# A change to a kernel

A Trainium2 kernel in raw Bass. Each change is traced through the code before it is run; then its result is given, and at the end why.

## The inputs

From the reference program:

~~~python
kernel_name = 'mk_seq_preln_d1_jaxref_r8_167e5a'
~~~

The reference program's inputs, by name, type and shape:

~~~text
L0_attn_x: float32 [2, 1024, 128]
L0_attn_Wq: float32 [128, 128]
L0_attn_bq: float32 [128]
L0_attn_Wk: float32 [128, 128]
L0_attn_bk: float32 [128]
L0_attn_Wv: float32 [128, 128]
L0_attn_bv: float32 [128]
L0_attn_Wo: float32 [128, 128]
L0_attn_bo: float32 [128]
L0_attn_rel_emb: float32 [32, 16]
L0_ffn_router_w: float32 [8, 128]
L0_ffn_router_b: float32 [8]
L0_ffn_w1: float32 [8, 128, 512]
L0_ffn_b1: float32 [8, 512]
L0_ffn_w2: float32 [8, 512, 128]
L0_ffn_b2: float32 [8, 128]
L0_ffn_gamma: float32 [128]
L0_ffn_beta: float32 [128]
~~~

## The kernel

This version passes the check below. Parts that the changes do not touch are left out, as marked.

~~~python
from contextlib import ExitStack
import numpy as np
import concourse.bass as bass
from concourse import mybir
F32 = mybir.dt.float32
BF16 = mybir.dt.bfloat16
FP16 = mybir.dt.float16
ALU = mybir.AluOpType
ACT = mybir.ActivationFunctionType
AX = mybir.AxisListType
B, N, D, H, HD = 2, 1024, 128, 16, 8
F = 512
NBUCKET, MAXDIST = 32, 128
SCALE = float(HD) ** -0.5
EPS = 1e-5
TILES = B * N // 128
TPB = N // 128
HG = 4
GPB = H // HG
G = B * GPB
NPART = 3
ROWS = NPART * NPART * HD
KS = ROWS
MROW = ROWS
KST = MROW + 2
IC = 512
NEG = -1.0e30
BSC = 64.0
LSC = 2048.0
MASK16 = -60000.0
BW = 384
NEARU = 240
XC = BW // 128
STEPS = [(ic, jb) for ic in range(N // IC) for jb in range(4 * (ic + 1))]
NSTEP = len(STEPS)
FIRST_STEP = {ic: STEPS.index((ic, 0)) for ic in range(N // IC)}
def step_cols(ic, jb):
    off = max(0, jb * 128 - ic * IC)
    return off, IC - off
def s_units():
    out = []
    for ib in range(TPB):
        if ib >= 2:
            w = (ib - 1) * 128
            pieces = [(0, min(w, 512), 0)] + ([(512, w - 512, 1)] if w > 512 else [])
            for j0, pw, piece in pieces:
                nh = min(HG, 512 // pw)
                for h0 in range(0, HG, nh):
                    out.append(("far", ib, list(range(h0, h0 + nh)), j0, pw, piece))
        nh = HG if ib == 0 else 2
        for h0 in range(0, HG, nh):
            out.append(("near", ib, list(range(h0, h0 + nh))))
        if ib == 3:
            split0 = len(out) - 1
    out.insert(split0 + 4, ("m", 0))
    out.append(("m", 1))
    return out, split0
UNITS, SPLIT0 = s_units()
NU = len(UNITS)
NSM = 3
SPLIT = {SPLIT0: 0, NU - 2: 1}
assert NU % NSM == 0
NEAR0, NEAR1 = 176, 240
def near_cols(ic, jb):
    i0 = ic * IC + step_cols(ic, jb)[0]
    out = []
    for c, n in enumerate((NEAR0, NEAR1)):
        end = min(jb * 128 + n, (ic + 1) * IC)
        if end > i0:
            out.append((c, i0 - jb * 128 + 64 - 64 * c, end - i0))
    return out
def unit_cost(u):
    if u[0] == "m":
        return 200
    if u[0] == "far":
        return len(u[2]) * u[4] + 60
    return len(u[2]) * ((128 if u[1] == 0 else 256) + 75)
def places():
    pts, t = [], 0.0
    for s in range(NSTEP):
        ic, jb = STEPS[(s + 1) % NSTEP]
        half = 2 * step_cols(ic, jb)[1] + (640 if near_cols(ic, jb) else 0)
        for pos, cost in enumerate((half, half, 4.2 * step_cols(*STEPS[s])[1])):
            t += cost
            pts.append((t, s, pos))
    costs = [unit_cost(u) for u in UNITS]
    out, own, done = {}, {}, 0.0
    for u in range(NU):
        at = t * (S_START + (S_END - S_START) * done / sum(costs[:-1]))
        if u == NU - 1:
            at = t * M1_AT
        done += costs[u]
        s, pos = next((s, pos) for c, s, pos in pts if c > at % t)
        (own if at >= t else out).setdefault((s, pos), []).append(u)
    return out, own
S_START, S_END, M1_AT = 0.15, 1.03, 1.06
NEXT_UNITS, OWN_UNITS = places()
T_AT = {2: 0, 4: 1}
QK_AT = {5: (0, 0), 6: (0, 1), 7: (1, 0), 8: (1, 1)}
V_AT = {10: 0, 12: 1}
RECIP_AFTER = (6, 14, 22, 30)
OWN0 = 17
def places0():
    own, out = {}, {}
    slots = [(s, pos) for s in range(FIRST_STEP[1] - 1) for pos in range(3)]
    for u in range(OWN0 + 2, NU - 1):
        own.setdefault(slots[(u - OWN0 - 2) * len(slots) // (NU - 3 - OWN0)], []).append(u)
    own[slots[-1]].append(NU - 1)
    out[slots[-1]] = list(range(FIRST0))
    slots = [(s, pos) for s in range(FIRST_STEP[1] - 1, NSTEP) for pos in range(3)]
    for u in range(FIRST0, NEXT0):
        out.setdefault(slots[(u - FIRST0) * len(slots) // (NEXT0 - FIRST0)], []).append(u)
    return out, own
FIRST0 = 6
NEXT0 = min(u for us in OWN_UNITS.values() for u in us)
NEXT_UNITS0, OWN_UNITS0 = places0()
WITHIN = [("y", 0), ("t", 0), ("h0", 0), ("y", 1), ("h1", 0), ("t", 1), ("h2", 0), ("h3", 0),
          ("h0", 1), ("h1", 1)]
WITHIN_AT = {1: 0, 4: 1, 5: 2, 6: 4, 8: 5, 9: 6, 10: 8, 11: 9}
AFTER = [("y", 2), ("o", 0), ("h2", 1), ("h3", 1), ("t", 2), ("o", 1), ("h0", 2), ("h1", 2), ("h2", 2),
# ... lines 121 to 123 left out
LAST_BANK = BANKS2[-1]
assert LAST_BANK == 1
def tasks_at(s):
    if s not in WITHIN_AT:
        return range(0)
    later = [v for k, v in WITHIN_AT.items() if k > s]
    return range(WITHIN_AT[s], min(later) if later else len(WITHIN))
def last_on_bank(n):
    return next((m for m in range(n - 1, -1, -1) if BANKS2[m] == BANKS2[n]), None)
def wait_apart(eng, semaphore, value):
    if not isinstance(value, int):
        value = eng.to_reg(value)
        eng.wait_ge(semaphore, 1)
    eng.wait_ge(semaphore, value)
def build(nc, x, early, late, vectors, table, out):
    ctx = ExitStack()
    with ctx:
        def sb(name, shape, dt=F32):
            return ctx.enter_context(nc.sbuf_tensor(name, shape, dt))
        def sem(name):
            return ctx.enter_context(nc.semaphore(name))
        X = sb("X", [128, TILES, D])
        XN = sb("XN", [128, TILES, D])
        xnT = sb("xnT", [128, B, N])
        QS = sb("QS", [128, B, 2, NPART, N], BF16)
        QA = sb("QA", [128, 2, 2, HG, IC], BF16)
        KA = sb("KA", [128, 2, 2, HG, IC], BF16)
        TT = sb("TT", [128, GPB, HG, NEARU], FP16)
        NBH = sb("NBH", [128, H, 256], BF16)
        VG = sb("VG", [128, TPB, G, HG, 2 * HD])
        PT = sb("PT", [128, 3, HG, IC])
        OT = sb("OT", [128, G, N])
        FM = sb("FM", [128, TPB, HG, 3])
        NM = sb("NM", [128, 2, 16])
        MC = sb("MC", [128, 2, 4, 2, HG], BF16)
        mrow = sb("mrow", [8, 2, IC], BF16)
        junk = sb("junk", [128, NSM, HG, 256], BF16)
        eps = sb("eps", [128, 1])
        idle = sb("idle", [128, IC], BF16)
        idb = sb("idb", [128, 128], BF16)
# ... lines 164 to 185 left out
        U = sb("U", [128, 2, IC])
        Z = sb("Z", [128, 2, IC])
        mhalf = sb("mhalf", [128, 4])
        work = QS[:, :, :, :, :].rearrange("p b q a n -> p (b q a n)").bitcast(F32)
        X1 = work[:, 4 * IC:8 * IC].rearrange("p (t d) -> p t d", d=D)
        T2 = [work[:, 8 * IC:9 * IC], work[:, 9 * IC:10 * IC]] + [
            OT[:, 0:1, c * IC:(c + 1) * IC].rearrange("p o n -> p (o n)") for c in range(2)]
        tT = work[:, 10 * IC:12 * IC].rearrange("p (c n) -> p c n", c=2)
        hid = [work[:, 0:4 * IC],
               KA[:, 0:1, :, :, :].rearrange("p o c h n -> p (o c h n)").bitcast(F32)]
        R = [PT[:, 1, :, :], OT[:, 4:6, :].rearrange("p g (c n) -> p (g c) n", n=IC)]
        TL = OT[:, 6:8, :].rearrange("p g n -> p (g n)").bitcast(FP16)[:, 0:NEARU * H]
        rev = PT[:, 0, :, :].rearrange("p h n -> p (h n)").bitcast(BF16)
        NUM, DEN = XN, xnT
        ps = ctx.enter_context(nc.psum_tensor("ps", [128, 8, 512], F32))
        ST = ps[:, 0:4, :].rearrange("p (b h) n -> p b h n", b=2)
        SM = ps[:, 4:4 + NSM, :]
        OV = ps[:, 7, :]
        qk_d = nc.dram_tensor("qk_scratch", (2, 2, NPART * G, HG * HD, IC), BF16, kind="Internal")
        f16_d = nc.dram_tensor("f16_scratch", (2, BW, H), FP16, kind="Internal")
        fr_d = nc.dram_tensor("fr_scratch", (BW, H), BF16, kind="Internal")
# ... lines 207 to 211 left out
        s_zero = sem("s_zero")
# ... lines 213 to 221 left out
        s_q3 = [[sem(f"s_q3{b}{x}") for x in "qk"] for b in range(B)]
# ... lines 223 to 239 left out
        s_ldqk = [[sem(f"s_ldqk{p}{i}") for i in range(2)] for p in range(2)]
        s_warm = sem("s_warm")
        s_smr = sem("s_smr")
        s_smf = sem("s_smf")
        s_dm = sem("s_dm")
        s_ms = sem("s_ms")
        s_md = [sem(f"s_md{i}") for i in range(2)]
# ... lines 247 to 265 left out
        s_p2 = sem("s_p2")
        e_out = [sem(f"e_out{i}") for i in range(2)]
        block = ctx.enter_context(nc.Block())
        GN = HG * HD * IC
        PN = G * GN
        def load_q(eng, g, p, c):
            for u in range(NPART):
                eng.dma_start(QA[u * NPART * HD:(u + 1) * NPART * HD, p, c, :, :].rearrange("r h n -> r (h n)"),
                              bass.AP(qk_d, g * GN + 2 * c * NPART * PN, [[HG * IC, HD], [PN, NPART], [1, HG * IC]])
                              ).then_inc(s_ldqk[p][c], 16)
        def load_k(eng, g, p, c):
            for u in range(NPART):
                eng.dma_start(KA[u * NPART * HD:(u + 1) * NPART * HD, p, c, :, :].rearrange("r h n -> r (h n)"),
                              bass.AP(qk_d, g * GN + ((2 * c + 1) * NPART + u) * PN,
                                      [[HG * IC, HD], [0, NPART], [1, HG * IC]])).then_inc(s_ldqk[p][c], 16)
        @block.sync
        def _(sp):
            xv = x.rearrange("b (t p) d -> p (b t) d", p=128)
            for k in range(2 * B):
                sp.dma_start(X[:, 4 * k:4 * k + 4, :], xv[:, 4 * k:4 * k + 4, :]).then_inc(s_x[k], 16)
            sp.dma_start(rows[:, :, :], bass.AP(vectors.tensor, 0, [[0, 128], [D, 5], [1, D]])).then_inc(s_rows, 16)
            def store(b, c, qk):
                sp.wait_ge(s_q3[b][qk], c + 1)
                sp.dma_start(bass.AP(qk_d, (2 * c + qk) * NPART * PN + b * GPB * GN, [[IC, 128], [PN, NPART], [1, IC]]),
                             QS[:, b, qk, :, c * IC:(c + 1) * IC]).then_inc(s_qst[b][c], 16)
            def load_half(g, p, c):
                load_q(sp, g, p, c)
                load_k(sp, g, p, c)
            def move_m(p, half, g):
                wait_apart(sp, s_smf, NU * g + (NU - 1 if half else UNITS.index(("m", 0))) + NSM + 1)
                sp.dma_start(QA[MROW:MROW + 2, p, half, :, :], mrow[:, half, :]).then_inc(s_md[half], 16)
            def gather(g, c0, c1, done):
                b, hg = g // GPB, g % GPB
                num = NUM[:, b * TPB:(b + 1) * TPB, :].rearrange("p t d -> p (t d)")
                for h in range(HG):
                    r0 = 32 * hg + HD * h
                    sp.dma_start(DEN[r0:r0 + HD, b, c0:c1], OT[32 * h + HD:32 * h + 2 * HD, g, c0:c1]).then_inc(done, 16)
                for h in range(HG):
                    r0 = 32 * hg + HD * h
                    sp.dma_start(num[r0:r0 + HD, c0:c1], OT[32 * h:32 * h + HD, g, c0:c1]).then_inc(done, 16)
            sp.wait_ge(s_f, 1)
            sp.dma_start(bass.AP(fr_d, 0, [[H, 128], [128 * H, XC], [1, H]]), Fr[:, :, :]).then_inc(s_fst[0], 16)
            sp.wait_ge(s_f, 2)
            for part in range(2):
                sp.dma_start(bass.AP(f16_d, part * BW * H, [[H, 128], [128 * H, XC], [1, H]]),
# ... lines 311 to 329 left out
            def gather_all(g):
                sp.wait_ge(s_ov, 2 + 2 * (g + 1))
                gather(g, 0, N, s_g[g // GPB])
# ... lines 333 to 343 left out
            def second_half(g, p):
                sp.wait_ge(s_str, 2 * NSTEP * (g - 1))
                load_half(g, p, 1)
# ... lines 347 to 358 left out
            for c in range(2):
                sp.wait_ge(s_ov, 2 + 2 * (G - 1) + c + 1)
                gather(G - 1, c * IC, (c + 1) * IC, s_g[2 + c])
            ov = out.rearrange("b (t p) d -> p (b t) d", p=128)
            for c in range(4):
                sp.wait_ge(e_u, c + 1)
                sp.dma_start(ov[:, 4 * c:4 * c + 4, :],
                             U[:, c % 2, :].rearrange("p (t d) -> p t d", t=4)).then_inc(e_out[c % 2], 16)
            sp.wait_ge(e_out[0], 32)
            sp.wait_ge(e_out[1], 32)
        @block.gpsimd
        def _(pool):
            def ones(p):
                nc.gpsimd.memset(KA[64:KST, p, :, :, :].rearrange("p c h n -> p (c h n)"), 1.0).then_inc(s_zero, 1)
            def add_bv(b):
                for half in range(2):
                    pool.wait_ge(s_vc, 2 * b + half + 1)
                    v = VG[:, 4 * half:4 * half + 4, b * GPB:(b + 1) * GPB, :, 0:HD].rearrange("p t g h d -> p t (g h) d")
                    bv = rows[:, 0, :].rearrange("p (o x d) -> p o x d", o=1, d=HD)
                    nc.gpsimd.tensor_tensor(v, v, bv.broadcast_to([128, 4, H, HD]), ALU.add).then_inc(s_v, 1)
            def second_batch_norm(k):
                pool.wait_ge(s_var, k + 1)
                v = tmp4[:, 4 * k:4 * k + 4]
                nc.gpsimd.tensor_scalar(v, mv[:, 4 * k:4 * k + 4, 1], EPS, None, ALU.add).then_inc(s_p1, 1)
                pool.wait_ge(s_p1, 2 * k - 3)
                nc.gpsimd.tensor_tensor(rs[:, 4 * k:4 * k + 4], v, mhalf[:, :], ALU.pow).then_inc(s_p1, 1)
# ... lines 385 to 419 left out
            def own(ins):
                np2[0] += 1
                ins.then_inc(s_p2, 1)
                pool.wait_ge(s_p2, np2[0])
            def rstd(c, dst, ready, done, n):
                pool.wait_ge(ready, n)
                v = tmp4[:, 4 * c:4 * c + 4]
                own(nc.gpsimd.tensor_scalar(v, mv[:, 4 * c:4 * c + 4, 1], EPS, None, ALU.add))
                nc.gpsimd.tensor_tensor(dst[:, 4 * c:4 * c + 4], v, mhalf[:, :], ALU.pow).then_inc(done, 1)
            def add_rows(c):
                pool.wait_ge(e_pe["t"], c + 1)
                t = T2[c].rearrange("p (t d) -> p t d", d=D)
                nc.gpsimd.tensor_tensor(t, t, rows[:, 4:5, :].broadcast_to([128, 4, D]), ALU.add).then_inc(e_tb, 1)
                x1 = X1[:, 4 * c:4 * c + 4, :]
                nc.gpsimd.tensor_tensor(x1, x1, rows[:, 3:4, :].broadcast_to([128, 4, D]), ALU.add).then_inc(e_xb, 1)
# ... lines 435 to 448 left out
        def _(act):
# ... lines 450 to 453 left out
            def turned(b, half):
                act.wait_ge(s_tp, TASK["T", b, half] + 1)
                nc.scalar.copy(xnT[:, b, half * IC:(half + 1) * IC], ps[:, BANK["T", b, half], :]).then_inc(s_xt, 1)
# ... lines 457 to 464 left out
            def copy_v(b):
                for half in range(2):
                    act.wait_ge(s_tp, TASK["V", b, half] + 1)
                    nc.scalar.copy(VG[:, 4 * half:4 * half + 4, b * GPB:(b + 1) * GPB, :, 0:HD].rearrange("p t g h d -> p t (g h) d"),
                                   ps[:, BANK["V", b, half], :].rearrange("p (t x d) -> p t x d", t=4, d=HD)
                                   ).then_inc(s_vc, 1)
            def copy_nbh(i):
                act.wait_ge(s_flip, i + 1)
                nc.scalar.copy(NBH[:, :, 32 * i:32 * i + 32],
                               ps[:, FLIP_BANK[i], :].rearrange("p (c h) -> p h c", h=H)).then_inc(s_nbh, 1)
            def deviation(k):
                act.wait_ge(s_var, k + 1)
                nc.scalar.activation(sd[:, 4 * k:4 * k + 4], mv[:, 4 * k:4 * k + 4, 1], ACT.Sqrt,
                                     bias=eps[:, :]).then_inc(s_sd, 1)
            def copy_tt(hg):
                nc.scalar.copy(TT[:, hg, :, :], TL.rearrange("p (u h) -> p h u", h=H)[:, HG * hg:HG * hg + HG, :]).then_inc(s_tt, 1)
# ... lines 481 to 512 left out
            def exps(g, s):
                off, w = step_cols(*STEPS[s])
                for q in range(2):
                    act.wait_ge(s_str, 2 * NSTEP * g + 2 * s + q + 1)
                    if q == 0:
                        act.wait_ge(s_pv, NSTEP * g + s + 1)
                    nc.scalar.activation(PT[:, s % 3, 2 * q:2 * q + 2, off:off + w],
                                         ST[:, q, :, off:off + w], ACT.Exp).then_inc(s_exp, 1)
            def sums(g, ic):
                act.wait_ge(s_pv, NSTEP * g + 3 + (NSTEP if ic else FIRST_STEP[1]))
                nc.scalar.copy(OT[:, bass.ds(g, 1), ic * IC:(ic + 1) * IC].rearrange("p o n -> p (o n)"),
                               OV[:, :]).then_inc(s_ov, 1)
            def group(g, last=False):
                for s in range(NSTEP):
                    if s + 1 < NSTEP:
                        exps(g, s + 1)
                    elif not last:
                        exps(g + 1, 0)
                    if s == FIRST_STEP[1] - 1:
                        sums(g, 0)
                    if last:
                        for n in tasks_at(s):
                            task(n)
                sums(g, 1)
            def task(n):
                kind, c = TASKS2[n]
                bank = ps[:, BANKS2[n], :]
                if kind == "t":
                    act.wait_ge(e_pe["t"], c + 1)
                    nc.scalar.copy(tT[:, c % 2, :], bank).then_inc(e_tTs, 1)
                elif kind[0] == "h":
                    f = int(kind[1])
                    act.wait_ge(e_pe["h"], h_count(n))
                    nc.scalar.activation(hid[c % 2][:, f * IC:(f + 1) * IC], bank, ACT.Relu,
                                         bias=cols[:, 4 + f:5 + f]).then_inc(e_hs, 1)
            exps(0, 0)
            for r in range(0, G // 2 - 1):
# ... lines 550 to 556 left out
        def _(dve):
            n0 = [0]
            def own(ins):
                n0[0] += 1
                ins.then_inc(s_d0, 1)
                dve.wait_ge(s_d0, n0[0])
# ... lines 563 to 576 left out
            def norm(k):
                dve.wait_ge(s_sd, k + 1)
                own(nc.vector.reciprocal(rs[:, 4 * k:4 * k + 4], sd[:, 4 * k:4 * k + 4]))
                for t in range(4 * k, 4 * k + 4):
                    last = nc.vector.tensor_scalar(XN[:, t, :], X[:, t, :], mv[:, t, 0:1], rs[:, t:t + 1],
                                                   ALU.subtract, ALU.mult)
                last.then_inc(s_xn, 1)
            def split(c, qk):
# ... lines 585 to 588 left out
                R_ = R[0][:, k, :]
# ... lines 590 to 606 left out
            def copy_nbh(i):
                dve.wait_ge(s_flip, i + 1)
                nc.vector.tensor_copy(NBH[:, :, 32 * i:32 * i + 32],
                                      ps[:, FLIP_BANK[i], :].rearrange("p (c h) -> p h c", h=H)).then_inc(s_nbd, 1)
# ... lines 611 to 625 left out
            def unit(g, p, k):
                u = UNITS[k]
                bank = SM[:, k % NSM, :]
                wait_apart(dve, s_smr, NU * g + k + 1)
                if u[0] == "m":
                    half = u[1]
                    nc.vector.tensor_copy(mrow[:, half, :], bank.bitcast(BF16)[0:8, 0:IC]).then_inc(s_smf, 1)
                    return
                ib, heads = u[1], u[2]
                if u[0] == "far":
                    w, piece = u[4], u[5]
                    nc.vector.tensor_reduce(FM[:, ib, heads[0]:heads[-1] + 1, piece],
                                            bank[:, 0:w * len(heads)].rearrange("p (h n) -> p h n", n=w),
                                            AX.X, ALU.max).then_inc(s_smf, 1)
                else:
                    w = 128 if ib == 0 else 256
                    nb = NBH[:, (g % GPB) * HG:(g % GPB + 1) * HG, :]
                    for i, h in enumerate(heads):
                        last = nc.vector.tensor_tensor_reduce(junk[:, k % NSM, i, 0:w], bank[:, i * w:(i + 1) * w],
                                                              nb[:, h, 256 - w:256], 1.0, NEG, ALU.add, ALU.max,
                                                              FM[:, ib, h, 2:3])
                    last.then_inc(s_smf, 1)
                if k in SPLIT:
                    half = SPLIT[k]
                    dve.wait_ge(s_smf, NU * g + k + NSM + 1)
                    fm = FM[:, 4 * half:4 * half + 4, :, :].rearrange("p i h q -> p (i h) q")
                    nm = NM[:, half, :]
                    m0, m1 = (MC[:, half, :, q, :] for q in range(2))
                    v = 4 * g + 2 * half
                    nc.vector.tensor_reduce(nm, fm, AX.X, ALU.max, negate=True).then_inc(s_dm, 1)
                    dve.wait_ge(s_dm, v + 1)
                    nm3 = nm.rearrange("p (i h) -> p i h", h=HG)
                    nc.vector.tensor_copy(m0, nm3).then_inc(s_dm, 1)
                    dve.wait_ge(s_dm, v + 2)
                    nc.vector.tensor_tensor(m1, nm3, m0, ALU.subtract).then_inc(s_ms, 1)
            def units(g, p, with_reciprocals=False):
                for k in range(NU - 1):
                    unit(g, p, k)
                    if with_reciprocals and k in RECIP_AFTER:
                        i = RECIP_AFTER.index(k)
                        if i == 0:
                            dve.wait_ge(s_g[0], 128 * GPB)
                        den = DEN[:, 0, 128 * i:128 * i + 128]
                        nc.vector.reciprocal(den, den).then_inc(s_rc, 1)
# ... lines 670 to 682 left out
            def own2(ins):
                n2[0] += 1
                ins.then_inc(s_d2, 1)
                dve.wait_ge(s_d2, n2[0])
            def invert(c, part, parts):
                w = IC // parts
                if c >= 2:
                    dve.wait_ge(s_g[1], 128 * (GPB - 1))
                    dve.wait_ge(s_g[c], 128)
                den = DEN[:, c // 2, (c % 2) * IC + part * w:(c % 2) * IC + (part + 1) * w]
                own2(nc.vector.reciprocal(den, den))
            def normalise(c):
                if c == 0:
                    dve.wait_ge(s_rc, len(RECIP_AFTER))
                num = NUM[:, 4 * c:4 * c + 4, :].rearrange("p t d -> p (t d)")
                nc.vector.tensor_tensor(num, num, DEN[:, c // 2, (c % 2) * IC:(c % 2 + 1) * IC],
                                        ALU.mult).then_inc(e_at, 1)
            def stats(src, c, done):
                for i in range(4):
                    last = nc.vector.bn_stats(st6[:, 4 * c + i, :], src(i))
                own2(last)
                for t in range(4 * c, 4 * c + 4):
                    last = nc.vector.bn_aggr(mv[:, t, :], st6[:, t, :])
                last.then_inc(done, 1)
            def residual(c):
                dve.wait_ge(e_pe["y"], c + 1)
                nc.vector.tensor_tensor(X1[:, 4 * c:4 * c + 4, :].rearrange("p t d -> p (t d)"),
                                        ps[:, BANKS2[TASKS2.index(("y", c))], :],
                                        X[:, 4 * c:4 * c + 4, :].rearrange("p t d -> p (t d)"), ALU.add).then_inc(e_x1, 1)
                dve.wait_ge(e_x1, c + 1)
                stats(lambda i: X1[:, 4 * c + i, :], c, e_v2)
            def norm2(c):
                dve.wait_ge(e_r2, c + 1)
                for i in range(4):
                    t = 4 * c + i
                    last = nc.vector.tensor_scalar(T2[c][:, i * 128:(i + 1) * 128], X1[:, t, :], mv[:, t, 0:1],
                                                   sd[:, t:t + 1], ALU.subtract, ALU.mult)
                last.then_inc(e_t, 1)
# ... lines 721 to 777 left out
        def _(pe):
            def task_f():
                for k in range(2 * XC):
                    last = nc.tensor.matmul(ps[:, BANK["F", 0, 0], k * H:(k + 1) * H],
                                            oh_s[:, k // XC, (k % XC) * 128:(k % XC + 1) * 128], emb_s[:, :],
                                            start=True, stop=True)
                last.then_inc(s_tp, 1)
            def task_t(b, half):
                pe.wait_ge(s_xn, 2 * b + half + 1)
                for i in range(4):
                    last = nc.tensor.transpose(ps[:, BANK["T", b, half], i * 128:(i + 1) * 128],
                                               XN[:, b * TPB + 4 * half + i, :], idf[:, :])
                last.then_inc(s_tp, 1)
            def task_qk(b, c, qk):
                pe.wait_ge(s_xt, 2 * b + c + 1)
                nc.tensor.matmul(ps[:, BANK["QK"[qk], b, c], :], (wq_s, wk_s)[qk][:, :],
                                 xnT[:, b, c * IC:(c + 1) * IC], start=True, stop=True).then_inc(s_tp, 1)
            def task_v(b, half):
                for i in range(4):
                    j0 = (4 * half + i) * 128
                    last = nc.tensor.matmul(ps[:, BANK["V", b, half], i * 128:(i + 1) * 128],
                                            xnT[:, b, j0:j0 + 128], wv_s[:, :], start=True, stop=True)
                last.then_inc(s_tp, 1)
            def task_qks(b, c):
                for qk in range(2):
                    task_qk(b, c, qk)
            def task_flip(i):
                if FLIP_BANK[i] < 2:
                    pe.wait_ge(s_vc, 2)
                if i >= 4:
                    pe.wait_ge(s_nbd if i % 2 else s_nbh, (i - 4) // 2 + 1)
                nc.tensor.matmul(ps[:, FLIP_BANK[i], :], flb[:, 64:192], rev[:, 512 * i:512 * i + 512],
                                 start=True, stop=True).then_inc(s_flip, 1)
            def keep_busy(bank, count):
                for _ in range(count):
                    nc.tensor.matmul(ps[:, bank, :], idle[:, 0:128], idle[:, :], start=True, stop=True)
# ... lines 814 to 828 left out
            pe.wait_ge(s_rev, 16)
            for i in range(8):
                task_flip(i)
            def unit(g, p, k):
                u = UNITS[k]
                bank = SM[:, k % NSM, :]
                pe.wait_ge(s_smf, NU * g + k + 1)
                if u[0] == "m":
                    half = u[1]
                    pe.wait_ge(s_ms, 2 * g + half + 1)
                    for i in range(4):
                        last = nc.tensor.transpose(bank.bitcast(BF16)[0:8, i * 128:(i + 1) * 128],
                                                   MC[:, half, i, :, :].rearrange("p q h -> p (q h)"), idb[:, :])
                    last.then_inc(s_smr, 1)
                    return
                ib, heads = u[1], u[2]
                if u[0] == "far":
                    j0, w = u[3], u[4]
                else:
                    j0, w = max(0, ib - 1) * 128, 128 if ib == 0 else 256
                cuts = [(j0, w)] if j0 // IC == (j0 + w - 1) // IC else [(j0, IC - j0), (IC, j0 + w - IC)]
                for i, h in enumerate(heads):
                    for j, n in cuts:
                        last = nc.tensor.matmul(bank[:, i * w + j - j0:i * w + j - j0 + n],
                                                QA[0:KS, p, ib // 4, h, (ib % 4) * 128:(ib % 4 + 1) * 128],
                                                KA[0:KS, p, j // IC, h, j % IC:j % IC + n], start=True, stop=True)
                last.then_inc(s_smr, 1)
            def scores(g, p, s, q):
                ic, jb = STEPS[s]
                off, w = step_cols(ic, jb)
                near = near_cols(ic, jb)
                if q == 0 and jb == 0:
                    pe.wait_ge(s_md[ic], 16 * g + 16)
                pe.wait_ge(s_exp, 2 * NSTEP * g + 2 * s + q + 1)
                for h in range(2 * q, 2 * q + 2):
                    last = nc.tensor.matmul(ST[:, q, h % 2, off:off + w],
                                            KA[0:KST, p, jb // 4, h, (jb % 4) * 128:(jb % 4 + 1) * 128],
                                            QA[0:KST, p, ic, h, off:off + w], start=True, stop=not near,
                                            skip_group_check=True)
                if not near:
                    last.then_inc(s_str, 1)
            def biases(hg, s):
                ic, jb = STEPS[s]
                off, w = step_cols(ic, jb)
                near = near_cols(ic, jb)
                for q in range(2 if near else 0):
                    for h in range(2 * q, 2 * q + 2):
                        for c, u0, n in near:
                            for e in range(2):
                                r0 = 64 * c + 32 * e
                                last = nc.tensor.matmul(ST[r0:r0 + 32, q, h % 2, off:off + n], flb[:, 32 * e:32 * e + 32],
                                                        TT[:, hg, h, u0:u0 + n], start=False, stop=True,
                                                        skip_group_check=True)
                    last.then_inc(s_str, 1)
            def values(g, p, s):
                ic, jb = STEPS[s]
                off, w = step_cols(ic, jb)
                if jb == 0:
                    pe.wait_ge(s_ov, 2 * g + ic + 2)
                pe.wait_ge(s_exp, 2 * NSTEP * g + 2 * s + 4)
                for h in range(HG):
                    last = nc.tensor.matmul(OV[32 * h:32 * h + 2 * HD, off:off + w], VG[:, jb, g, h, :],
                                            PT[:, s % 3, h, off:off + w], start=(jb == 0),
                                            stop=(jb == 4 * ic + 3), skip_group_check=True)
                last.then_inc(s_pv, 1)
            def task(n):
# ... lines 895 to 921 left out
                else:
                    def tile_of(i):
                        return ps[:, LAST_BANK + i, 0:128] if c == 3 else bank[:, i * 128:(i + 1) * 128]
                    if c == 3:
# ... lines 926 to 929 left out
                    for k, (f, i) in enumerate(order):
                        if k < 4 or (c == 3 and i == 0):
                            pe.wait_ge(e_hs, h_count(TASKS2.index((f"h{f}", c))))
                        last = nc.tensor.matmul(tile_of(i), hid[c % 2][:, f * IC + i * 128:f * IC + (i + 1) * 128],
                                                w2_s[:, f, :], start=(f == 0), stop=(f == 3), skip_group_check=True)
                last.then_inc(e_pe[kind[0]], 1)
            def group(g, p, load, last=False, first=False):
                def s_units_at(s, pos):
                    for k in (OWN_UNITS0 if first else OWN_UNITS).get((s, pos), []):
                        unit(g, p, k)
                    if not last:
                        for k in (NEXT_UNITS0 if first else NEXT_UNITS).get((s, pos), []):
                            if k in HALF_UNITS:
                                pe.wait_ge(s_ldqk[1 - p][HALF_UNITS[k]], 96 * load)
                            unit(g + 1, 1 - p, k)
                for s in range(NSTEP):
                    if s + 1 < NSTEP:
                        at = (g, p, s + 1)
                    else:
                        at = None if last else (g + 1, 1 - p, 0)
                        if g + 1 < GPB:
                            pe.wait_ge(s_tt, g + 2)
                    if at:
                        scores(*at, 0)
                    s_units_at(s, 0)
                    if at:
                        scores(*at, 1)
                    s_units_at(s, 1)
                    if at:
                        biases(at[0] % GPB, at[2])
                    if s == 0 and g % GPB == 0:
                        pe.wait_ge(s_v, 2 + 2 * (g // GPB))
                        pe.wait_ge(s_zero, 3)
                    values(g, p, s)
                    s_units_at(s, 2)
                    if last:
                        for n in tasks_at(s):
                            task(n)
            HALF_UNITS = {0: 0, min(k for k, u in enumerate(UNITS) if u[0] != "m" and u[1] >= 4): 1}
            pe.wait_ge(s_q3[0][1], 2)
            pe.wait_ge(s_nbh, 4)
            pe.wait_ge(s_nbd, 4)
            keep_busy(4, 6)
            for k in range(OWN0):
                if k in T_AT:
                    task_t(1, T_AT[k])
                if k in QK_AT:
                    task_qk(1, *QK_AT[k])
                if k in V_AT:
                    if k == min(V_AT):
                        pe.wait_ge(s_r, 2)
                    task_v(1, V_AT[k])
                if k in HALF_UNITS:
                    pe.wait_ge(s_ldqk[0][HALF_UNITS[k]], 96)
                unit(0, 0, k)
            pe.wait_ge(s_r, 4)
            pe.wait_ge(s_vc, 4)
            nc.tensor.matmul(ps[0:64, 0, 0:64], flb[:, 0:64], flb[:, 0:64], start=True, stop=True).then_inc(s_pv, 3)
            keep_busy(1, 12)
            pe.wait_ge(s_tt, 1)
            for q in range(2):
                scores(0, 0, 0, q)
                unit(0, 0, OWN0 + q)
            biases(0, 0)
            group(0, 0, 1, first=True)
            group(1, 1, 2)
# ... lines 996 to 1004 left out
def h_count(n):
    return sum(k[0] == "h" for k, _ in TASKS2[:n + 1])
def stage0_tasks():
    order = [("F", 0, 0)]
    for half in range(2):
# ... lines 1010 to 1012 left out
    bank = {("F", 0, 0): 6}
# ... lines 1014 to 1018 left out
TASK, BANK = stage0_tasks()
FLIP_BANK = [6, 7, 0, 1, 6, 7, 0, 1]
def _bucket(n):
    n = np.asarray(n)
    exact = NBUCKET // 2
    large = exact + (np.log(np.maximum(n, 1).astype(np.float32) / np.float32(exact))
                     / np.float32(np.log(MAXDIST / exact)) * np.float32(NBUCKET - exact)).astype(np.int32)
    return np.where(n < exact, np.maximum(n, 0), np.minimum(large, NBUCKET - 1))
def _constants():
    n = np.arange(BW) - 127
    oh = np.zeros((NBUCKET, BW), np.float32)
    ok = n >= 0
    oh[_bucket(n[ok]), np.nonzero(ok)[0]] += 1.0
    oh[NBUCKET - 1, ok] -= 1.0
    mask_hi = np.where(ok, 0.0, MASK16).astype(np.float32)
    m = np.arange(BW)
    nr = 255 - m
    okr = nr >= 0
    ohr = np.zeros((NBUCKET, BW), np.float32)
    ohr[_bucket(nr[okr]), np.nonzero(okr)[0]] += 1.0
    ohr[NBUCKET - 1, okr] -= 1.0
    mask_rev = np.where(okr, 0.0, NEG).astype(np.float32)
    flip = np.zeros((128, 64), np.float32)
    for r in range(64):
        flip[r, 63 - r] = BSC
        flip[64 + r, 63 - r] = BSC / LSC
    flip = np.concatenate([flip, np.eye(128, dtype=np.float32)[::-1]], 1)
    return np.stack([oh, ohr], 1), np.stack([mask_hi, mask_rev]).reshape(2 * XC, 128).T, flip
def kernel(L0_attn_x, L0_attn_Wq, L0_attn_bq, L0_attn_Wk, L0_attn_bk, L0_attn_Wv, L0_attn_bv, L0_attn_Wo,
# ... lines 1048 to 1052 left out
    from concourse.bass_utils import run_bass_kernel_spmd as _run
    onehot, mask, flip = _constants()
    col = lambda v: _np.asarray(v).reshape(-1, D).T
    order = _np.arange(D).reshape(GPB, HG, HD).transpose(0, 2, 1).reshape(-1)
    early = _np.concatenate([_np.asarray(L0_attn_Wq)[order].T, _np.asarray(L0_attn_Wk)[order].T, _np.asarray(L0_attn_Wv).T,
                             _np.eye(D, dtype=_np.float32), flip, col(_np.asarray(L0_attn_bq)[order]), col(_np.asarray(L0_attn_bk)[order]),
                             col(_np.asarray(L0_ffn_b2)[0]), _np.full((D, 1), EPS, _np.float32),
# ... lines 1060 to 1071 left out
    for k, a in arrays.items():
        ins[k] = nc.dram_tensor("in_" + k, a.shape, _mybir.dt.from_np(a.dtype), kind="ExternalInput").ap()
        feed["in_" + k] = a
    out = nc.dram_tensor("out_0", (B, N, D), F32, kind="ExternalOutput").ap()
# ... lines 1076 to 1079 left out
~~~

## The check

Each version is built for the chip and then run in the instruction-level simulator with its race detector on. The run must end, and the outputs must be finite and agree with the reference within bounds. A version can fail by a data race, a semaphore race, a deadlock, NaN or inf, wrong values, a read of memory that it has not written, or a refusal by the build. The simulator fills memory that was never written with NaN and refuses most reads of bytes that still belong to an earlier tile.

## Change 1, to the kernel above

~~~diff
--- before.py
+++ after.py
@@ -19,9 +19,9 @@
 GPB = H // HG
 G = B * GPB
 NPART = 3
-ROWS = NPART * NPART * HD
-KS = ROWS
-MROW = ROWS
+HP = HG // 2
+KS = (NPART * 2 + 1) * HD
+MROW = KS
 KST = MROW + 2
 IC = 512
 NEG = -1.0e30
@@ -44,20 +44,21 @@
             w = (ib - 1) * 128
             pieces = [(0, min(w, 512), 0)] + ([(512, w - 512, 1)] if w > 512 else [])
             for j0, pw, piece in pieces:
-                nh = min(HG, 512 // pw)
-                for h0 in range(0, HG, nh):
-                    out.append(("far", ib, list(range(h0, h0 + nh)), j0, pw, piece))
-        nh = HG if ib == 0 else 2
-        for h0 in range(0, HG, nh):
-            out.append(("near", ib, list(range(h0, h0 + nh))))
+                nh = min(HP, 512 // pw)
+                for q0 in range(0, HP, nh):
+                    for e in range(2):
+                        out.append(("far", ib, [2 * q + e for q in range(q0, q0 + nh)], j0, pw, piece))
+        for e in range(2):
+            out.append(("near", ib, [2 * q + e for q in range(HP)]))
         if ib == 3:
             split0 = len(out) - 1
-    out.insert(split0 + 4, ("m", 0))
+    out.insert(split0 + 5, ("m", 0))
     out.append(("m", 1))
     return out, split0
 UNITS, SPLIT0 = s_units()
 NU = len(UNITS)
 NSM = 3
+JOBS = [k for k in range(NU) if UNITS[k][0] == "m" or UNITS[k][2][0] == 0]
 SPLIT = {SPLIT0: 0, NU - 2: 1}
 assert NU % NSM == 0
 NEAR0, NEAR1 = 176, 240
@@ -84,32 +85,33 @@
             t += cost
             pts.append((t, s, pos))
     costs = [unit_cost(u) for u in UNITS]
-    out, own, done = {}, {}, 0.0
-    for u in range(NU):
-        at = t * (S_START + (S_END - S_START) * done / sum(costs[:-1]))
+    out, own = {}, {}
+    for u in JOBS:
+        at = t * (S_START + (S_END - S_START) * sum(costs[:u]) / sum(costs[:-1]))
         if u == NU - 1:
             at = t * M1_AT
-        done += costs[u]
         s, pos = next((s, pos) for c, s, pos in pts if c > at % t)
         (own if at >= t else out).setdefault((s, pos), []).append(u)
     return out, own
 S_START, S_END, M1_AT = 0.15, 1.03, 1.06
 NEXT_UNITS, OWN_UNITS = places()
 T_AT = {2: 0, 4: 1}
-QK_AT = {5: (0, 0), 6: (0, 1), 7: (1, 0), 8: (1, 1)}
+QK_AT = {6: ((0, 0), (0, 1)), 8: ((1, 0), (1, 1))}
 V_AT = {10: 0, 12: 1}
 RECIP_AFTER = (6, 14, 22, 30)
 OWN0 = 17
 def places0():
     own, out = {}, {}
     slots = [(s, pos) for s in range(FIRST_STEP[1] - 1) for pos in range(3)]
-    for u in range(OWN0 + 2, NU - 1):
-        own.setdefault(slots[(u - OWN0 - 2) * len(slots) // (NU - 3 - OWN0)], []).append(u)
+    for u in JOBS:
+        if OWN0 + 4 <= u < NU - 1:
+            own.setdefault(slots[(u - OWN0 - 4) * len(slots) // (NU - 5 - OWN0)], []).append(u)
     own[slots[-1]].append(NU - 1)
-    out[slots[-1]] = list(range(FIRST0))
+    out[slots[-1]] = [u for u in JOBS if u < FIRST0]
     slots = [(s, pos) for s in range(FIRST_STEP[1] - 1, NSTEP) for pos in range(3)]
-    for u in range(FIRST0, NEXT0):
-        out.setdefault(slots[(u - FIRST0) * len(slots) // (NEXT0 - FIRST0)], []).append(u)
+    for u in JOBS:
+        if FIRST0 <= u < NEXT0:
+            out.setdefault(slots[(u - FIRST0) * len(slots) // (NEXT0 - FIRST0)], []).append(u)
     return out, own
 FIRST0 = 6
 NEXT0 = min(u for us in OWN_UNITS.values() for u in us)
@@ -146,8 +148,8 @@
         XN = sb("XN", [128, TILES, D])
         xnT = sb("xnT", [128, B, N])
         QS = sb("QS", [128, B, 2, NPART, N], BF16)
-        QA = sb("QA", [128, 2, 2, HG, IC], BF16)
-        KA = sb("KA", [128, 2, 2, HG, IC], BF16)
+        QA = sb("QA", [128, 2, 2, HP, IC], BF16)
+        KA = sb("KA", [128, 2, 2, HP, IC], BF16)
         TT = sb("TT", [128, GPB, HG, NEARU], FP16)
         NBH = sb("NBH", [128, H, 256], BF16)
         VG = sb("VG", [128, TPB, G, HG, 2 * HD])
@@ -155,7 +157,7 @@
         OT = sb("OT", [128, G, N])
         FM = sb("FM", [128, TPB, HG, 3])
         NM = sb("NM", [128, 2, 16])
-        MC = sb("MC", [128, 2, 4, 2, HG], BF16)
+        MC = sb("MC", [128, 2, 4, 2, 2, HP], BF16)
         mrow = sb("mrow", [8, 2, IC], BF16)
         junk = sb("junk", [128, NSM, HG, 256], BF16)
         eps = sb("eps", [128, 1])
@@ -191,8 +193,12 @@
         T2 = [work[:, 8 * IC:9 * IC], work[:, 9 * IC:10 * IC]] + [
             OT[:, 0:1, c * IC:(c + 1) * IC].rearrange("p o n -> p (o n)") for c in range(2)]
         tT = work[:, 10 * IC:12 * IC].rearrange("p (c n) -> p c n", c=2)
-        hid = [work[:, 0:4 * IC],
-               KA[:, 0:1, :, :, :].rearrange("p o c h n -> p (o c h n)").bitcast(F32)]
+        hid = [work[:, 0:4 * IC]] + [
+            a[:, 0:1, :, :, :].rearrange("p o c h n -> p (o c h n)").bitcast(F32) for a in (QA, KA)]
+        def hidden(c, f):
+            if c % 2 == 0:
+                return hid[0][:, f * IC:(f + 1) * IC]
+            return hid[1 + f // 2][:, (f % 2) * IC:(f % 2 + 1) * IC]
         R = [PT[:, 1, :, :], OT[:, 4:6, :].rearrange("p g (c n) -> p (g c) n", n=IC)]
         TL = OT[:, 6:8, :].rearrange("p g n -> p (g n)").bitcast(FP16)[:, 0:NEARU * H]
         rev = PT[:, 0, :, :].rearrange("p h n -> p (h n)").bitcast(BF16)
@@ -266,18 +272,31 @@
         s_p2 = sem("s_p2")
         e_out = [sem(f"e_out{i}") for i in range(2)]
         block = ctx.enter_context(nc.Block())
+        LOADED = 16 * 12
         GN = HG * HD * IC
         PN = G * GN
         def load_q(eng, g, p, c):
-            for u in range(NPART):
-                eng.dma_start(QA[u * NPART * HD:(u + 1) * NPART * HD, p, c, :, :].rearrange("r h n -> r (h n)"),
-                              bass.AP(qk_d, g * GN + 2 * c * NPART * PN, [[HG * IC, HD], [PN, NPART], [1, HG * IC]])
+            at = g * GN + 2 * c * NPART * PN
+            for e in range(2):
+                for u in range(2):
+                    r0 = 64 * e + 24 * u
+                    eng.dma_start(QA[r0:r0 + 24, p, c, :, :].rearrange("r h n -> r (h n)"),
+                                  bass.AP(qk_d, at + e * HP * IC, [[HG * IC, HD], [PN, NPART], [1, HP * IC]])
+                                  ).then_inc(s_ldqk[p][c], 16)
+                eng.dma_start(QA[64 * e + 48:64 * e + KS, p, c, :, :].rearrange("r h n -> r (h n)"),
+                              bass.AP(qk_d, at + e * HP * IC, [[HG * IC, HD], [1, HP * IC]])
                               ).then_inc(s_ldqk[p][c], 16)
         def load_k(eng, g, p, c):
-            for u in range(NPART):
-                eng.dma_start(KA[u * NPART * HD:(u + 1) * NPART * HD, p, c, :, :].rearrange("r h n -> r (h n)"),
-                              bass.AP(qk_d, g * GN + ((2 * c + 1) * NPART + u) * PN,
-                                      [[HG * IC, HD], [0, NPART], [1, HG * IC]])).then_inc(s_ldqk[p][c], 16)
+            at = g * GN + (2 * c + 1) * NPART * PN
+            for e in range(2):
+                for u in range(2):
+                    r0 = 64 * e + 24 * u
+                    eng.dma_start(KA[r0:r0 + 24, p, c, :, :].rearrange("r h n -> r (h n)"),
+                                  bass.AP(qk_d, at + u * PN + e * HP * IC, [[HG * IC, HD], [0, NPART], [1, HP * IC]])
+                                  ).then_inc(s_ldqk[p][c], 16)
+                eng.dma_start(KA[64 * e + 48:64 * e + KS, p, c, :, :].rearrange("r h n -> r (h n)"),
+                              bass.AP(qk_d, at + 2 * PN + e * HP * IC, [[HG * IC, HD], [1, HP * IC]])
+                              ).then_inc(s_ldqk[p][c], 16)
         @block.sync
         def _(sp):
             xv = x.rearrange("b (t p) d -> p (b t) d", p=128)
@@ -293,7 +312,10 @@
                 load_k(sp, g, p, c)
             def move_m(p, half, g):
                 wait_apart(sp, s_smf, NU * g + (NU - 1 if half else UNITS.index(("m", 0))) + NSM + 1)
-                sp.dma_start(QA[MROW:MROW + 2, p, half, :, :], mrow[:, half, :]).then_inc(s_md[half], 16)
+                for e in range(2):
+                    r0 = 64 * e + MROW
+                    sp.dma_start(QA[r0:r0 + 2, p, half, :, :],
+                                 mrow[4 * e:4 * e + 4, half, :]).then_inc(s_md[half], 16)
             def gather(g, c0, c1, done):
                 b, hg = g // GPB, g % GPB
                 num = NUM[:, b * TPB:(b + 1) * TPB, :].rearrange("p t d -> p (t d)")
@@ -369,7 +391,7 @@
         @block.gpsimd
         def _(pool):
             def ones(p):
-                nc.gpsimd.memset(KA[64:KST, p, :, :, :].rearrange("p c h n -> p (c h n)"), 1.0).then_inc(s_zero, 1)
+                nc.gpsimd.memset(KA[:, p, :, :, :].rearrange("p c h n -> p (c h n)"), 1.0).then_inc(s_zero, 1)
             def add_bv(b):
                 for half in range(2):
                     pool.wait_ge(s_vc, 2 * b + half + 1)
@@ -543,7 +565,7 @@
                 elif kind[0] == "h":
                     f = int(kind[1])
                     act.wait_ge(e_pe["h"], h_count(n))
-                    nc.scalar.activation(hid[c % 2][:, f * IC:(f + 1) * IC], bank, ACT.Relu,
+                    nc.scalar.activation(hidden(c, f), bank, ACT.Relu,
                                          bias=cols[:, 4 + f:5 + f]).then_inc(e_hs, 1)
             exps(0, 0)
             for r in range(0, G // 2 - 1):
@@ -634,7 +656,7 @@
                 ib, heads = u[1], u[2]
                 if u[0] == "far":
                     w, piece = u[4], u[5]
-                    nc.vector.tensor_reduce(FM[:, ib, heads[0]:heads[-1] + 1, piece],
+                    nc.vector.tensor_reduce(FM[:, ib, heads[0]:heads[-1] + 1:2, piece],
                                             bank[:, 0:w * len(heads)].rearrange("p (h n) -> p h n", n=w),
                                             AX.X, ALU.max).then_inc(s_smf, 1)
                 else:
@@ -650,11 +672,11 @@
                     dve.wait_ge(s_smf, NU * g + k + NSM + 1)
                     fm = FM[:, 4 * half:4 * half + 4, :, :].rearrange("p i h q -> p (i h) q")
                     nm = NM[:, half, :]
-                    m0, m1 = (MC[:, half, :, q, :] for q in range(2))
+                    m0, m1 = (MC[:, half, :, :, q, :] for q in range(2))
                     v = 4 * g + 2 * half
                     nc.vector.tensor_reduce(nm, fm, AX.X, ALU.max, negate=True).then_inc(s_dm, 1)
                     dve.wait_ge(s_dm, v + 1)
-                    nm3 = nm.rearrange("p (i h) -> p i h", h=HG)
+                    nm3 = nm.rearrange("p (i q e) -> p i e q", q=HP, e=2)
                     nc.vector.tensor_copy(m0, nm3).then_inc(s_dm, 1)
                     dve.wait_ge(s_dm, v + 2)
                     nc.vector.tensor_tensor(m1, nm3, m0, ALU.subtract).then_inc(s_ms, 1)
@@ -829,41 +851,44 @@
             pe.wait_ge(s_rev, 16)
             for i in range(8):
                 task_flip(i)
-            def unit(g, p, k):
+            def job(g, p, k):
                 u = UNITS[k]
-                bank = SM[:, k % NSM, :]
-                pe.wait_ge(s_smf, NU * g + k + 1)
                 if u[0] == "m":
-                    half = u[1]
+                    bank, half = SM[:, k % NSM, :], u[1]
+                    pe.wait_ge(s_smf, NU * g + k + 1)
                     pe.wait_ge(s_ms, 2 * g + half + 1)
                     for i in range(4):
                         last = nc.tensor.transpose(bank.bitcast(BF16)[0:8, i * 128:(i + 1) * 128],
-                                                   MC[:, half, i, :, :].rearrange("p q h -> p (q h)"), idb[:, :])
+                                                   MC[:, half, i, :, :, :].rearrange("p e q h -> p (e q h)"), idb[:, :])
                     last.then_inc(s_smr, 1)
                     return
-                ib, heads = u[1], u[2]
+                ib = u[1]
                 if u[0] == "far":
                     j0, w = u[3], u[4]
                 else:
                     j0, w = max(0, ib - 1) * 128, 128 if ib == 0 else 256
                 cuts = [(j0, w)] if j0 // IC == (j0 + w - 1) // IC else [(j0, IC - j0), (IC, j0 + w - IC)]
-                for i, h in enumerate(heads):
-                    for j, n in cuts:
-                        last = nc.tensor.matmul(bank[:, i * w + j - j0:i * w + j - j0 + n],
-                                                QA[0:KS, p, ib // 4, h, (ib % 4) * 128:(ib % 4 + 1) * 128],
-                                                KA[0:KS, p, j // IC, h, j % IC:j % IC + n], start=True, stop=True)
-                last.then_inc(s_smr, 1)
+                pieces = [(i, h // 2, j, n) for i, h in enumerate(u[2]) for j, n in cuts]
+                pe.wait_ge(s_smf, NU * g + k + 2)
+                for m, (i, q, j, n) in enumerate(pieces):
+                    for e in range(2):
+                        last = nc.tensor.matmul(SM[:, (k + e) % NSM, i * w + j - j0:i * w + j - j0 + n],
+                                                QA[64 * e:64 * e + KS, p, ib // 4, q, (ib % 4) * 128:(ib % 4 + 1) * 128],
+                                                KA[64 * e:64 * e + KS, p, j // IC, q, j % IC:j % IC + n],
+                                                start=True, stop=True)
+                        if m == len(pieces) - 1:
+                            last.then_inc(s_smr, 1)
             def scores(g, p, s, q):
                 ic, jb = STEPS[s]
                 off, w = step_cols(ic, jb)
                 near = near_cols(ic, jb)
                 if q == 0 and jb == 0:
-                    pe.wait_ge(s_md[ic], 16 * g + 16)
+                    pe.wait_ge(s_md[ic], 32 * g + 32)
                 pe.wait_ge(s_exp, 2 * NSTEP * g + 2 * s + q + 1)
-                for h in range(2 * q, 2 * q + 2):
-                    last = nc.tensor.matmul(ST[:, q, h % 2, off:off + w],
-                                            KA[0:KST, p, jb // 4, h, (jb % 4) * 128:(jb % 4 + 1) * 128],
-                                            QA[0:KST, p, ic, h, off:off + w], start=True, stop=not near,
+                for e in range(2):
+                    last = nc.tensor.matmul(ST[:, q, e, off:off + w],
+                                            KA[64 * e:64 * e + KST, p, jb // 4, q, (jb % 4) * 128:(jb % 4 + 1) * 128],
+                                            QA[64 * e:64 * e + KST, p, ic, q, off:off + w], start=True, stop=not near,
                                             skip_group_check=True)
                 if not near:
                     last.then_inc(s_str, 1)
@@ -930,18 +955,18 @@
                     for k, (f, i) in enumerate(order):
                         if k < 4 or (c == 3 and i == 0):
                             pe.wait_ge(e_hs, h_count(TASKS2.index((f"h{f}", c))))
-                        last = nc.tensor.matmul(tile_of(i), hid[c % 2][:, f * IC + i * 128:f * IC + (i + 1) * 128],
+                        last = nc.tensor.matmul(tile_of(i), hidden(c, f)[:, i * 128:(i + 1) * 128],
                                                 w2_s[:, f, :], start=(f == 0), stop=(f == 3), skip_group_check=True)
                 last.then_inc(e_pe[kind[0]], 1)
             def group(g, p, load, last=False, first=False):
                 def s_units_at(s, pos):
                     for k in (OWN_UNITS0 if first else OWN_UNITS).get((s, pos), []):
-                        unit(g, p, k)
+                        job(g, p, k)
                     if not last:
                         for k in (NEXT_UNITS0 if first else NEXT_UNITS).get((s, pos), []):
                             if k in HALF_UNITS:
-                                pe.wait_ge(s_ldqk[1 - p][HALF_UNITS[k]], 96 * load)
-                            unit(g + 1, 1 - p, k)
+                                pe.wait_ge(s_ldqk[1 - p][HALF_UNITS[k]], LOADED * load)
+                            job(g + 1, 1 - p, k)
                 for s in range(NSTEP):
                     if s + 1 < NSTEP:
                         at = (g, p, s + 1)
@@ -970,18 +995,18 @@
             pe.wait_ge(s_nbh, 4)
             pe.wait_ge(s_nbd, 4)
             keep_busy(4, 6)
-            for k in range(OWN0):
+            for k in JOBS[:JOBS.index(OWN0)]:
                 if k in T_AT:
                     task_t(1, T_AT[k])
-                if k in QK_AT:
-                    task_qk(1, *QK_AT[k])
+                for c, qk in QK_AT.get(k, ()):
+                    task_qk(1, c, qk)
                 if k in V_AT:
                     if k == min(V_AT):
                         pe.wait_ge(s_r, 2)
                     task_v(1, V_AT[k])
                 if k in HALF_UNITS:
-                    pe.wait_ge(s_ldqk[0][HALF_UNITS[k]], 96)
-                unit(0, 0, k)
+                    pe.wait_ge(s_ldqk[0][HALF_UNITS[k]], LOADED)
+                job(0, 0, k)
             pe.wait_ge(s_r, 4)
             pe.wait_ge(s_vc, 4)
             nc.tensor.matmul(ps[0:64, 0, 0:64], flb[:, 0:64], flb[:, 0:64], start=True, stop=True).then_inc(s_pv, 3)
@@ -989,7 +1014,7 @@
             pe.wait_ge(s_tt, 1)
             for q in range(2):
                 scores(0, 0, 0, q)
-                unit(0, 0, OWN0 + q)
+                job(0, 0, OWN0 + 2 * q)
             biases(0, 0)
             group(0, 0, 1, first=True)
             group(1, 1, 2)
@@ -1053,7 +1078,7 @@
     from concourse.bass_utils import run_bass_kernel_spmd as _run
     onehot, mask, flip = _constants()
     col = lambda v: _np.asarray(v).reshape(-1, D).T
-    order = _np.arange(D).reshape(GPB, HG, HD).transpose(0, 2, 1).reshape(-1)
+    order = _np.arange(D).reshape(GPB, HP, 2, HD).transpose(0, 3, 2, 1).reshape(-1)
     early = _np.concatenate([_np.asarray(L0_attn_Wq)[order].T, _np.asarray(L0_attn_Wk)[order].T, _np.asarray(L0_attn_Wv).T,
                              _np.eye(D, dtype=_np.float32), flip, col(_np.asarray(L0_attn_bq)[order]), col(_np.asarray(L0_attn_bk)[order]),
                              col(_np.asarray(L0_ffn_b2)[0]), _np.full((D, 1), EPS, _np.float32),
~~~

### Trace

1. The hunks, in order.
 - Constants: HP=2, KS=(3*2+1)*8=56, MROW=56, KST=58.
 - `s_units`: heads are listed by parity, and `("m", 0)` goes to `split0 + 5`. `JOBS` is new.
 - `places`, `QK_AT` and `places0` iterate over `JOBS`.
 - QA and KA hold HP heads per row. MC gains an axis. `hidden` spans QA and KA.
 - `load_q` and `load_k` make 6 DMAs each, with LOADED=192.
 - `move_m` makes two DMAs on `s_md`. `ones` covers all of KA.
 - DVE: the far slice has step 2, and m0, m1 and nm3 are re-axed.
 - PE: `unit` becomes `job`, writing two SM banks with two `s_smr` increments. `scores` is split by row half.
 - FFN reads use `hidden`. The prologue runs `JOBS[:JOBS.index(OWN0)]`, then `job(0, 0, OWN0 + 2 * q)`. The weight order changes.

2. Unit list by hand.
 - ib0: near 0,1. ib1: near 2,3. ib2: far 4,5 and near 6,7. ib3: far 8,9 and near 10,11, so `split0`=11.
 - ib4: pw=384 gives `nh = min(2, 512 // 384)` = 1, so q0 runs 0,1. Far 12=[0], 13=[1], 14=[2], 15=[3].
 - `("m", 0)` is at index 16. ib4 near is 17,18.
 - ib5: far 19..22, near 23,24. ib6: far 25..28 (512 columns), 29,30 (128 columns), near 31,32. ib7: far 33..36, 37,38, near 39,40. `("m", 1)` is 41.
 - NU=42 and 42 % 3 = 0, so the assertion holds. SPLIT is {11:0, 40:1}. The insertion at 16 falls between pairs.

3. Do the new DMA layouts fit? The weight order is (hg, hd, e, q), so scratch row hd*4 + 2e + q starts at e*HP*IC within stride HG*IC. Source of 24 rows times 1024 elements equals the destination of 24 rows times 2*512. Rows 48..55 take the seventh product. Six q plus six k DMAs give 192 = LOADED. This closes on the counts.

4. Does the max row move keep its shape? MC flattens (e, part, head) to 8 columns, hence partitions 4e+2*part+h of mrow. `mrow[4 * e:4 * e + 4, half, :]` is 4*512=2048 elements, and the QA destination is 2*2*512=2048. Two DMAs of 16 match `32 * g + 32`. nm3 has i=4, e=2, q=2, the shape of m0. The far slice `heads[0]:heads[-1] + 1:2` selects [0,2], [1,3] or one head, as listed.

5. Are the paired matmuls legal? The operands start at partitions 0 and 64 with K=56 or 58, ending at 122 at most. The Trainium skill's PSUM page says different row tiles may not write one bank at once. Here e=0 and e=1 go to banks `(k + e) % NSM`, and in `scores` to ST banks e, so they differ.

6. Is the pair's guard on `s_smf` sufficient? The old guard k+1 with unit k-3 finished implies an initial count of 3 (k-2 units plus 3). The pair also needs unit k-2 done: k-1+3 = k+2, exactly the new wait. Each e signals `s_smr` once, in program order, and matmuls complete in order. DVE unit k waits for k+1, which fits if every unit has an issuer.

7. Does every unit have an issuer? `JOBS` takes k where `UNITS[k][0] == "m" or UNITS[k][2][0] == 0`. A far job covers only `pieces` from `u[2]` and e in 0,1, meaning units k and k+1. JOBS is 0,2,4,6,8,10,12,16,17,19,23,25,29,31,33,37,39,41. Unit 14 has heads [2], so its first head is not 0. It is absent, and job 12 covers 12 and 13 alone. Units 14 and 15 have no matmul at all. The same holds for 21,22, 27,28 and 35,36.

8. Does the missing pair stop at import instead? In `places0`, (39-21)*9//(42-5-17) = 162//20 = 8, so `own[slots[-1]]` exists. `OWN_UNITS` contains 41 at least, so `min` works. `JOBS.index(17)` is found. T_AT, QK_AT and V_AT keys 2,4,6,8,10,12 are all in JOBS, as is HALF_UNITS key 12. Nothing printed raises.

9. Prologue with real values.
 - Jobs 0..12 give seven pairs, so `s_smr` = 14. DVE units 0..13 finish, so `s_smf` = 3+14 = 17. The split after unit 11 waits for 0+11+4 = 15, which is met, and raises `s_ms` to 1.
 - Job 16 waits `s_smf` >= 17 and `s_ms` >= 1, both met. It transposes into SM bank 16%3=1 and raises `s_smr` to 15.
 - DVE unit 14 waits for 15 and passes on the transpose's increment. It reads bank 14%3=2, left by unit 11, and `s_smf` becomes 18.
 - DVE unit 15 waits for `s_smr` >= 16. PE has given 15.

10. Can PE supply the sixteenth? After the prologue loop come the small matmul on bank 0 and `keep_busy`, neither touching `s_smr`. Then `scores(0, 0, 0, 0)` waits `s_md[0] >= 32`. Those DMAs sit behind `move_m`, which waits `s_smf >= 16 + NSM + 1` = 20. `s_smf` is 18 and needs DVE units 15 and 16. Unit 15 waits for PE, PE waits for SP, SP waits for DVE. The cycle is closed. Job 17, the next raiser of `s_smr`, is issued after that wait.

11. Could a race come first? Unit 14 reads bank 2, last written by job 10's e=1 half, ordered by `s_smr` >= 12. Jobs 12 and 16 write banks 0 and 1 only, and the rewrite of bank 1 waits for DVE unit 13. No race arises in these printed accesses. `ones` now clears KA rows that the loads fill, but the old memset from 64 already overlapped loaded rows 64..71. The lines calling it are left out, so no finding rests on it.

12. The FFN hidden buffers: QA p=0 and KA p=0 each hold 2*2*512 bf16 = 1024 fp32 = two f slices, and `hidden` indexes 0 and 1 within each. Sizes fit, and this lies after the stall.

13. Weighing: the omitted head-2 leads in `JOBS` leave units 14 and 15 without producers. The stall occurs in group 0 on every schedule, before any output. The wrong maximum computed by unit 14 would matter only later. The forecast is a deadlock among PE, DVE and SP.

Verdict before the run: it deadlocks (chance of passing: 2 in 100).

### Result

The version deadlocked.

~~~text
DeadlockException: Deadlock detected!
simulate(): machine quiescent with 29 timeline(s) still parked — deadlock:
  core 0 I-1326: parked on SemWait { wait: SyncWait { sync_type: semaphore, id: 148, ant_name: Some("s_smr"), wait_mode: sem_ge_imm, wait_value: Some(16), wait_reg: None }, receive_overhead_ns: 7 }
  core 0 I-2533: parked on SemWait { wait: SyncWait { sync_type: semaphore, id: 152, ant_name: Some("s_md0"), wait_mode: sem_ge_imm, wait_value: Some(32), wait_reg: None }, receive_overhead_ns: 12 }
  core 0 I-500: parked on SemWait { wait: SyncWait { sync_type: semaphore, id: 170, ant_name: Some("e_v2"), wait_mode: sem_ge_imm, wait_value: Some(1), wait_reg: None }, receive_overhead_ns: 35 }
[cut]
~~~

## Trying a fix

Steps 7, 9 and 10 found this fault. `JOBS` drops leads with heads `[2]`, so unit 15 parks on `s_smr` 16 while PE, at 15, parks on `s_md0` 32. The lead test must accept every pair's even head; jobs 14, 21, 27 and 35 then exist. The shown message ends at a cut.

~~~diff
--- before.py
+++ after.py
@@ -59,5 +59,5 @@
 NU = len(UNITS)
 NSM = 3
-JOBS = [k for k in range(NU) if UNITS[k][0] == "m" or UNITS[k][2][0] == 0]
+JOBS = [k for k in range(NU) if UNITS[k][0] == "m" or UNITS[k][2][0] % 2 == 0]
 SPLIT = {SPLIT0: 0, NU - 2: 1}
 assert NU % NSM == 0
~~~

`JOBS` now covers all 42 units: 20 pairs and two `m` jobs. Before `scores(0, 0, 0, 0)` PE raises `s_smr` to 17, DVE finishes unit 16 at `s_smf` 20, and `move_m` can run both DMAs. Job 14 writes banks 2 and 0 behind `s_smf` 16. `places0` keeps job 39 in slot 8. Left-out waits on `s_md`, or bank reuse around the moved `QK_AT` tasks, could still hide a fault, but the printed counts agree. Chance of passing: 84 in 100.

The patched version passed the check.

The run confirms that the one-line patch cures the fault under the check; the patched version was not run on a chip. It adds no wait and gives up no part of the change, since each pair still shares one job. The check raised neither of the forecast's doubts, about left-out `s_md` waits and about bank reuse. No other printed line needs the same mend.

## Why change 1 failed

The deciding rule, one producer increment for each consumer wait, comes from the code. Before the change, `for k in range(OWN0)` and the loops in `places` and `places0` took every unit index without a filter, and each `unit` call raised `s_smr` once, so no piece width could leave a unit out. A chip would hang too: the Trainium skill's page on hangs names an unsatisfiable set of semaphore waits as a cause (not run).

The trace in hindsight. Step 7 decided it by listing `JOBS`; steps 9 and 10 carried it to the stall, and their counts hold. Two side remarks are wrong and change nothing: step 1 says that `QK_AT` iterates over `JOBS`, but it is only a dictionary whose keys are now 6 and 8, and step 11 says that `ones` clears rows, but it writes 1.0 to them. The patched version settles, for the check, the points of steps 3, 5, 6 and 12 on loads, row halves, the k + 2 guard and `hidden`. The wider `ones` memset, which step 11 left open because its call lines are left out, raises no complaint there either. The wrong maximum that step 13 mentions for unit 14 goes away with job 14 in place.

To carry over. When one issued job starts to serve a pair of work units, list the selected indices for every piece width, including those where a piece holds a single head, and match producer increments to consumer waits one by one.
